# A change to a kernel

A Trainium2 kernel in raw Bass. Each change is traced through the code before it is run; then its result is given, and at the end why.

## The inputs

From the reference program:

~~~python
kernel_name = 'mk_conv_seq_d4_conv_nhwc256_r2_e030a0'
~~~

The reference program's inputs, by name, type and shape:

~~~text
x: float32 [4, 64, 128, 128]
L0_conv_w1: float32 [16, 64]
L0_conv_bn1_gamma: float32 [16]
L0_conv_bn1_beta: float32 [16]
L0_conv_bn1_mean: float32 [16]
L0_conv_bn1_var: float32 [16]
L0_conv_x_min: float32 [16, 4]
L0_conv_x_max: float32 [16, 4]
L0_conv_y_min: float32 [16, 4]
L0_conv_y_max: float32 [16, 4]
L0_conv_bn2_gamma: float32 [64]
L0_conv_bn2_beta: float32 [64]
L0_conv_bn2_mean: float32 [64]
L0_conv_bn2_var: float32 [64]
L1_conv_ln1_w: float32 [4, 64]
L1_conv_ln1_b: float32 [4, 64]
L1_conv_ln2_w: float32 [4, 64]
L1_conv_ln2_b: float32 [4, 64]
L1_conv_w1: float32 [4, 2, 64, 64]
L1_conv_w2: float32 [4, 2, 64, 64]
L1_conv_b1: float32 [4, 2, 64]
L1_conv_b2: float32 [4, 2, 64]
L1_conv_mlp_w1: float32 [4, 64, 256]
L1_conv_mlp_b1: float32 [4, 256]
L1_conv_mlp_w2: float32 [4, 256, 64]
L1_conv_mlp_b2: float32 [4, 64]
L2_conv_w1: float32 [16, 64]
L2_conv_bn1_gamma: float32 [16]
L2_conv_bn1_beta: float32 [16]
L2_conv_bn1_mean: float32 [16]
L2_conv_bn1_var: float32 [16]
L2_conv_x_min: float32 [16, 4]
L2_conv_x_max: float32 [16, 4]
L2_conv_y_min: float32 [16, 4]
L2_conv_y_max: float32 [16, 4]
L2_conv_bn2_gamma: float32 [64]
L2_conv_bn2_beta: float32 [64]
L2_conv_bn2_mean: float32 [64]
L2_conv_bn2_var: float32 [64]
L3_conv_w1: float32 [16, 64]
L3_conv_bn1_gamma: float32 [16]
L3_conv_bn1_beta: float32 [16]
L3_conv_bn1_mean: float32 [16]
L3_conv_bn1_var: float32 [16]
L3_conv_x_min: float32 [16, 4]
L3_conv_x_max: float32 [16, 4]
L3_conv_y_min: float32 [16, 4]
L3_conv_y_max: float32 [16, 4]
L3_conv_bn2_gamma: float32 [64]
L3_conv_bn2_beta: float32 [64]
L3_conv_bn2_mean: float32 [64]
L3_conv_bn2_var: float32 [64]
~~~

## The kernel

This version passes the check below. Parts that the changes do not touch are left out, as marked.

~~~python
from contextlib import ExitStack
import numpy as np
import concourse.bass as bass
from concourse import mybir
F32 = mybir.dt.float32
F16 = mybir.dt.float16
I32 = mybir.dt.int32
ALU = mybir.AluOpType
ACT = mybir.ActivationFunctionType
AX = mybir.AxisListType
P = 128
B, C = 4, 64
NB = 4
K = C // NB
HALF = P // 2
# ... lines 16 to 20 left out
BANK = 512
UNITS = 4 * B
RING = 8
U_ROWS = HALF // 4
U_CHUNKS = U_ROWS * P // BANK
# ... lines 26 to 29 left out
def constants():
# ... lines 31 to 37 left out
    out[DFT_H][HALF + 1:] = -np.sin(turn[HALF + 1:])
    out[DFT_HI] = np.cos(turn)
    out[DFT_HI][:, HALF + 1:] = np.sin(turn[:, HALF + 1:])
# ... lines 41 to 43 left out
    real[0], real[HALF] = 1 / P, np.cos(turn[HALF]) / P
    imag = -2 * np.sin(turn[1:HALF]) / P
    out[IDFT_E][:KW], out[IDFT_E][KW:] = real, imag
    out[IDFT_O][0], out[IDFT_O][HALF] = real[0], real[HALF]
    out[IDFT_O][1:HALF], out[IDFT_O][KW:] = -imag, real[1:HALF]
# ... lines 49 to 53 left out
def chain(eng, sem, count, ins):
    count[0] += 1
    ins.then_inc(sem, 1)
    eng.wait_ge(sem, count[0])
# ... lines 58 to 65 left out
def box_layer(nc, layer, const, w, turns, src, dst, zd, s_par, s_z_out):
    tag = f"box{layer}"
    par_before, z_before = layer * 16 * N_PAR, layer * 16 * UNITS // 4
    with ExitStack() as ctx:
        def sb(name, shape):
            return ctx.enter_context(nc.sbuf_tensor(f"{tag}_{name}", shape, F32))
# ... lines 72 to 75 left out
        banks = [psum(f"bank{i}") for i in range(8)]
# ... lines 77 to 92 left out
        raw = sb("raw", [P, 3, 4, NB, P])
# ... lines 94 to 101 left out
        s_step, s_sqrt, s_var = (sem(x) for x in ("step", "sqrt", "var"))
# ... lines 103 to 106 left out
        s_raw, s_clip, s_taps, s_bn2 = sem("raw"), sem("clip"), sem("taps"), sem("bn2")
# ... lines 108 to 123 left out
        def run(eng, group):
            group(0)
            with eng.Fori(1, GROUPS_K - 2) as i:
# ... lines 127 to 129 left out
        with nc.Block() as block:
# ... lines 131 to 175 left out
            def _(pool):
# ... lines 177 to 184 left out
                def store_unit(t):
                    b, part = divmod(t, UNITS // B)
                    pool.wait_ge((s_z_dve, s_z_act)[t % 2], t // 2 + 1)
                    to = zd[b].rearrange("k (t j r) q -> t j k (r q)", t=UNITS // B, j=2 * U_CHUNKS)[part]
                    pool.dma_start(to, zs[:, t % 4, :]).then_inc(s_z_out[t % 4], 16)
                def make_raw(i, u):
                    if not is_first_group(i):
                        pool.wait_ge(s_taps, i * 3 + u - 2)
                    for axis in range(2):
                        e = edges[:, axis, :, bass.ds((i * 3 + u) * NB, NB)]
                        d = delta[:, axis, None, None, :].broadcast_to([P, 2, NB, P])
                        ins = nc.gpsimd.tensor_tensor(raw[:, u, 2 * axis:2 * axis + 2], d,
                                                      e[:, :, :, None].broadcast_to([P, 2, NB, P]), ALU.add)
# ... lines 198 to 213 left out
            def _(dve):
                n = [0]
                V = nc.vector
                def make_taps(i, u, part):
                    k = i * 3 + u
                    r = raw[:, u].rearrange("p (a m) n i -> p a m (n i)", a=2)
                    if part == 0:
                        dve.wait_ge(s_raw, k + 1)
                        V.tensor_scalar(raw[:, u], raw[:, u], 0.0, 1.0, ALU.max, ALU.min).then_inc(s_clip, 1)
                    elif part == 1:
# ... lines 224 to 227 left out
                        V.tensor_tensor(taps[:, u].rearrange("p a n i -> p a (n i)"), r[:, :, 0], r[:, :, 1],
                                        ALU.subtract).then_inc(s_taps, 1)
                dve.wait_ge(s_par1, 16 * 4)
                V.memset(w1bd[:], 0.0)
                V.tensor_scalar(inv1[:], bn1r[:, 1, :], BN1_EPS, None, ALU.add).then_inc(s_var1, 1)
                dve.wait_ge(s_sqrt1, 1)
                chain(dve, s_step, n, V.reciprocal(inv1[:], inv1[:]))
                chain(dve, s_step, n, V.tensor_tensor(inv1[:], inv1[:], bn1r[:, 0, :], ALU.mult))
                for h in range(2):
                    V.tensor_tensor(w1bd[h * C:(h + 1) * C, h * K:(h + 1) * K], w1t[h * C:(h + 1) * C, :],
                                    inv1[h * C:(h + 1) * C, :], ALU.mult).then_inc(s_w1, 1)
                dve.wait_ge(s_par_c, 16 * 4)
                V.tensor_scalar(inv1c[:], bn1c[:, 0:1], BN1_EPS, None, ALU.add).then_inc(s_var, 1)
                dve.wait_ge(s_sqrt, 1)
                chain(dve, s_step, n, V.reciprocal(inv1c[:], inv1c[:]))
                chain(dve, s_step, n, V.tensor_tensor(inv1c[:], inv1c[:], bn1c[:, 1:2], ALU.mult))
                chain(dve, s_step, n, V.tensor_tensor(bias1[:, 0:1], inv1c[:], bn1c[:, 2:3], ALU.mult))
                V.tensor_tensor(bias1[:, 1:2], bn1c[:, 3:4], bias1[:, 0:1], ALU.subtract).then_inc(s_bias1, 1)
                def second_bn():
                    dve.wait_ge(s_par, par_before + 16 * N_PAR)
                    V.tensor_scalar(t2[:, 0, :], bn2[:, 3, :], BN2_EPS, None, ALU.add).then_inc(s_var, 1)
                    dve.wait_ge(s_sqrt, 2)
                    chain(dve, s_step, n, V.reciprocal(t2[:, 0, :], t2[:, 0, :]))
                    chain(dve, s_step, n, V.tensor_tensor(t2[:, 0, :], t2[:, 0, :], bn2[:, 0, :], ALU.mult))
                    V.tensor_tensor(bias2, t2[:, 0, :], bn2[:, 2, :], ALU.mult)
                    V.tensor_tensor(t2[:, 1, :], edges[:, 0, 0, :], edges[:, 0, 1, :], ALU.subtract)
                    chain(dve, s_step, n, V.tensor_tensor(t2[:, 2, :], edges[:, 1, 0, :], edges[:, 1, 1, :],
                                                          ALU.subtract))
                    V.tensor_tensor(bias2, bn2[:, 1, :], bias2, ALU.subtract)
                    chain(dve, s_step, n, V.tensor_tensor(t2[:, 1, :], t2[:, 1, :], t2[:, 2, :], ALU.mult))
                    chain(dve, s_step, n, V.reciprocal(t2[:, 2, :], t2[:, 1, :]))
                    V.tensor_tensor(scale2, t2[:, 0, :], t2[:, 2, :], ALU.mult).then_inc(s_bn2, 1)
                    dve.wait_ge(s_bn2, 1)
                dve.wait_ge(s_bias1, 1)
                for t in range(0, UNITS, 2):
# ... lines 263 to 265 left out
                    V.tensor_scalar(zs[:, t % 4, :], banks[z_banks[t % 4]][:], bias1[:, 1:2], None, ALU.add
# ... lines 267 to 277 left out
                def group(i):
                    for l in range(steps(i)):
# ... lines 280 to 285 left out
                        V.tensor_tensor(summed[:, l % 2], pre[:, l % 2], res, ALU.add).then_inc(s_sum, 1)
# ... lines 287 to 335 left out
            def _(pe):
                pe.wait_ge(s_w1, 2)
                for t in range(UNITS):
# ... lines 339 to 341 left out
                    for j in range(U_CHUNKS):
                        mm = nc.tensor.matmul(banks[z_banks[t % 4]][j * 2 * K:(j + 1) * 2 * K, :], w1bd[:],
                                              xc[:, t % RING, j * BANK:(j + 1) * BANK], start=True, stop=True)
                    mm.then_inc(s_z_mm, 1)
# ... lines 346 to 358 left out
                def second(i, l):
# ... lines 360 to 369 left out
                    for j in range(NB):
                        h, t = half1[:, l % 2, j, :], taps[:, u, 1, j, :]
                        mm = nc.tensor.matmul(banks[2 + l % 3][:, j * P:(j + 1) * P], t if turns else h,
                                              h if turns else t, start=True, stop=True)
                    mm.then_inc(s_f2, 1)
# ... lines 375 to 382 left out
        clear(nc, [s_par1, s_par_c, s_var1, s_sqrt1, s_w1, s_bias1, s_step, s_sqrt, s_var, s_z_mm, s_z_dve, s_z_act]
# ... lines 384 to 393 left out
HB = 8
BLOCKS = P // HB
SH = 2 * HB
LOADS = 4
POOL_SHARE = 20
INVERSES = HALF // HB
SETS = 4
ROOTS = SETS + 2
# ... lines 402 to 404 left out
UPPER_STRIPS = (7, 6, 5, 4)
def chunk(i):
    return 1 if i == 0 else 4
def first_kw(i):
    return HALF if i == 0 else 4 * (i - 1)
def block_row(q):
    return STRIP_ORDER[q // 2] * SH + q % 2 * HB
# ... lines 412 to 424 left out
def square_number(kind, k, u, last):
# ... lines 426 to 428 left out
    return order.index((kind, k, u))
def root_step(nc, dve, step, n, view, j):
    V = nc.vector
# ... lines 432 to 434 left out
    if j == 0:
        ins = V.scalar_tensor_tensor(out=v, in0=total, scalar=-1.0 / (C * C), in1=total, op0=ALU.mult, op1=ALU.mult)
    elif j == 1:
        ins = V.scalar_tensor_tensor(out=v, in0=total_sq, scalar=1.0 / C, in1=v, op0=ALU.mult, op1=ALU.add)
    elif j == 2:
        ins = V.tensor_scalar(v, v, 0.0, LN_EPS, ALU.max, ALU.add)
    elif j == 3:
        ins = V.tensor_scalar(r.bitcast(I32), v.bitcast(I32), 1, None, ALU.logical_shift_right)
    elif j == 4:
        ins = V.tensor_scalar(r.bitcast(I32), r.bitcast(I32), -1.0, float(RSQRT_GUESS), ALU.mult, ALU.add)
    elif j % 3 == 2:
        ins = V.tensor_tensor(total, r, r, ALU.mult)
    elif j % 3 == 0:
        ins = V.scalar_tensor_tensor(out=total, in0=total, scalar=-0.5, in1=v, op0=ALU.mult, op1=ALU.mult)
    else:
        ins = V.scalar_tensor_tensor(out=r, in0=total, scalar=1.5, in1=r, op0=ALU.add, op1=ALU.mult)
    n[0] += 1
    return ins.then_inc(step, 1)
def inverse_std(nc, dve, step, n, view, between={}):
    for j in range(ROOT_STEPS):
        root_step(nc, dve, step, n, view, j)
        if j in between:
            between[j]()
    dve.wait_ge(step, n[0])
def afno_layers(nc, const, w, src, dst):
    with ExitStack() as ctx:
        def sb(name, shape, dtype=F32):
            return ctx.enter_context(nc.sbuf_tensor(f"a_{name}", shape, dtype))
        def sem(name):
            s = ctx.enter_context(nc.semaphore(f"a_{name}"))
            sems.append(s)
            return s
        def psum(name, cols=BANK):
            return ctx.enter_context(nc.psum_tensor(f"a_{name}", [P, cols], F32))
        sems = []
        low_banks = [psum(f"bank{i}") for i in range(4)]
        wide = [psum(f"wide{i}", 2 * BANK) for i in range(2)]
        bank = [t[:] for t in low_banks] + [wide[i // 2][:, i % 2 * BANK:(i % 2 + 1) * BANK] for i in range(4)]
# ... lines 473 to 478 stand in the diff
        iy = flat.rearrange("p (h c) -> p h c", c=C)
        hidden = sb("hidden", [P, 2, HC, 2 * BANK])
        squares = hidden[:].rearrange("p r j (c h) -> p r (j c) h", h=P)
        delta = sb("delta", [P, 2, BANK])
# ... lines 483 to 489 stand in the diff
        mag = sb("mag", [P, 2, 4, 2, C])
        top = sb("top", [P, 2, 4, C])
        ends = sb("ends", [P, 2, 2, C])
        sums = sb("sums", [P, P, LOADS])
        whole = sb("whole", [P, 4, P])
        stat = sb("stat", [P, 4, ROOTS, 2, 2 * SH])
        ident, dft_w, dft_h, dft_hi, idft_e, idft_o, sym_e, sym_o, centre = (
            sb(n, [P, P]) for n in ("ident", "dft_w", "dft_h", "dft_hi", "idft_e", "idft_o", "sym_e", "sym_o", "centre"))
        mix1, mix1_s, mix1_fold, mix2 = (sb(n, [P, P]) for n in ("mix1", "mix1_s", "mix1_fold", "mix2"))
        mix1_b, mix1_b0 = sb("mix1_b", [P, 1]), sb("mix1_b0", [P, 1])
        mix2_b = sb("mix2_b", [P, 2, C])
        ln1 = sb("ln1", [P, 2])
        ln2 = sb("ln2", [P, 2])
        up, up_s, up_fold = (sb(n, [P, HID]) for n in ("up", "up_s", "up_fold"))
        up_b = sb("up_b", [P, 2 * HC])
        down = sb("down", [P, HC, C])
        down_b = sb("down_b", [P, 1])
        s_part, s_store = [sem(f"part{i}") for i in range(LOADS)], [sem(f"store{i}") for i in range(LOADS)]
        sems.clear()
        s_const, s_w_mix, s_w, s_sums, s_squares = (sem(n) for n in ("const", "w_mix", "w", "sums", "squares"))
        s_copied = [sem(f"copied{i}") for i in range(LOADS)]
        s_pe_sums, s_std, s_pool_std = sem("pe_sums"), sem("std"), sem("pool_std")
        s_step, s_act_step, s_pool_step = sem("step"), sem("act_step"), sem("pool_step")
        s_sq, s_sq_read, s_y, s_fold = sem("sq"), sem("sq_read"), sem("y"), sem("fold")
        s_wscaled, s_upscaled, s_wfold, s_wready = (sem(n) for n in ("wscaled", "upscaled", "wfold", "wready"))
        s_zero = sem("zero")
        s_fw, s_g_dve, s_g_act = sem("fw"), sem("g_dve"), sem("g_act")
        s_fh, s_xf, s_mix1, s_o1, s_mix2, s_o2 = (sem(n) for n in ("fh", "xf", "mix1", "o1", "mix2", "o2"))
        s_mag, s_top, s_masked = (sem(n) for n in ("mag", "top", "masked"))
        s_sym, s_ends = sem("sym"), sem("ends")
        s_ih, s_iy = sem("ih"), [sem("iy_dve"), sem("iy_act")]
        s_iw, s_odd, s_even, s_x, s_x_up = (sem(n) for n in ("iw", "odd", "even", "x", "x_up"))
        s_root = sem("root")
        s_y2, s_tr, s_yc, s_up, s_hid, s_down, s_delta, s_back, s_res = (
            sem(n) for n in ("y2", "tr", "yc", "up", "hid", "down", "delta", "back", "res"))
        def four(a):
            return a.rearrange("p (a b) -> p a b", a=4)
        def rows(a):
# ... lines 528 to 535 stand in the diff
            copy(g[HALF:P, 1:KW - 1, 0, cs], im[HALF:P])
            chain(eng, step, count, negate(g[HALF:P, :, 1, cs], re[HALF:P]))
            copy(g[0:HALF + 1, :, 0, cs], re[0:HALF + 1])
            return copy(g[0:HALF + 1, 1:KW - 1, 1, cs], im[0:HALF + 1])
        with nc.Block() as block:
            @block.sync
            def _(sp):
                for t, i in ((ident, IDENT), (dft_w, DFT_W), (dft_h, DFT_H), (dft_hi, DFT_HI), (idft_e, IDFT_E),
                             (idft_o, IDFT_O), (sym_e, SYM_E), (sym_o, SYM_O), (centre, CENTRE)):
                    sp.dma_start(t[:], const[i]).then_inc(s_const, 16)
                sp.wait_ge(s_const, 16 * 9)
        clear(nc, (s_const,))
        nc.all_engine_barrier()
        parts = [slice(i * C // LOADS, (i + 1) * C // LOADS) for i in range(LOADS)]
        STORE_ORDER = (2, 3, 0, 1)
        def image_in():
# ... lines 552 to 564 stand in the diff
                    for i, cs in enumerate(parts):
                        act.wait_ge(s_part[i], 16)
                        if i >= 2:
                            act.wait_ge(s_sums, i)
                        nc.scalar.activation(squares[:, i % 2], raw[:, cs, :], ACT.Square).then_inc(s_squares, 1)
                    for i in STORE_ORDER[1:]:
                        nc.scalar.activation(xt[:, parts[i], :], raw[:, parts[i], :], ACT.Copy).then_inc(s_copied[i], 1)
                @block.gpsimd
                def _(pool):
                    i = STORE_ORDER[0]
# ... lines 575 to 582 stand in the diff
                    fold_image(nc.gpsimd, slice(C - POOL_SHARE, C))
                @block.tensor
                def _(pe):
                    first, last = GROUPS // LOADS, GROUPS - 1
                    for i in range(first, GROUPS):
                        if i % (GROUPS // LOADS) == 0:
                            pe.wait_ge(s_part[i * LOADS // GROUPS], 16)
                        mm = nc.tensor.matmul(bank[0], ident[:], raw[:, 4 * i:4 * i + 4, :].rearrange("p c h -> p (c h)"),
                                              start=i == first, stop=i == last)
                    mm.then_inc(s_pe_sums, 1)
                @block.vector
                def _(dve):
                    n = [0]
                    V = nc.vector
                    dve.wait_ge(s_part[0], 16)
                    V.tensor_reduce(whole[:, 0, :], raw[:, parts[0], :].rearrange("p c h -> p h c"), AX.X, ALU.add
                                    ).then_inc(s_sums, 1)
                    for i in range(LOADS):
                        dve.wait_ge(s_squares, i + 1)
                        V.tensor_reduce(sums[:, :, i], squares[:, i % 2].rearrange("p c h -> p h c"), AX.X, ALU.add
                                        ).then_inc(s_sums, 1)
                    dve.wait_ge(s_pe_sums, 1)
                    chain(dve, s_step, n, V.tensor_reduce(whole[:, 2, :], four(bank[0]).rearrange("p a h -> p h a"),
                                                          AX.X, ALU.add))
                    dve.wait_ge(s_sums, LOADS + 1)
                    V.tensor_tensor(whole[:, 0, :], whole[:, 0, :], whole[:, 2, :], ALU.add)
                    chain(dve, s_step, n, V.tensor_reduce(whole[:, 1, :], sums[:], AX.X, ALU.add))
# ... lines 610 to 617 stand in the diff
            clear(nc, (*s_part, *s_store, *s_copied, s_squares, s_sums, s_pe_sums, s_std, s_pool_std, s_step))
            nc.all_engine_barrier()
        def afno_block(l, last):
            with nc.Block() as block:
                @block.sync
                def _(sp):
                    with nc.allow_non_contiguous_dma("small weights"):
                        loads = []
                        for t, n in ((mix1, "w1"), (mix2, "w2")):
                            for i in range(2):
                                for j in range(2):
                                    loads.append((t[i * C:(i + 1) * C, j * C:(j + 1) * C], w[n][l, (i + j) % 2]))
                        for t, n in ((ln1, "ln1"), (ln2, "ln2")):
                            for i in range(2):
                                loads.append((t[i * C:(i + 1) * C, 0:1],
                                              w[n + "_w"][l].rearrange("(c a) -> c a", a=1)))
                            loads.append((t[0:C, 1:2], w[n + "_b"][l].rearrange("(c a) -> c a", a=1)))
                        loads.append((mix1_b[:], w["b1"][l].rearrange("r (c a) -> (r c) a", a=1)))
                        loads.append((mix2_b[:].rearrange("p r c -> p (r c)"),
                                      w["b2"][l].rearrange("r c -> (r c)").partition_broadcast(P)))
                        for i in range(2):
                            loads.append((up[i * C:(i + 1) * C, :], w["mlp_w1"][l]))
                        loads.append((up_b[:, 0:HC], w["mlp_b1"][l].rearrange("(j p) -> p j", p=P)))
                        loads.append((down[:], w["mlp_w2"][l].rearrange("(j p) c -> p j c", p=P)))
                        for i in range(2):
                            loads.append((down_b[i * C:(i + 1) * C, :],
                                          w["mlp_b2"][l].rearrange("(c a) -> c a", a=1)))
                        assert len(loads) == N_WLOAD
                        for j, (o, i) in enumerate(loads):
                            sp.dma_start(o, i).then_inc(s_w_mix if j < N_WLOAD_MIX else s_w, 16)
                    if last:
                        sp.wait_ge(s_iw, INVERSES)
                        for i, cs in enumerate(parts):
                            sp.dma_start(raw[:, cs, :], src[(b + 1) % B][:, cs, :]).then_inc(s_part[i], 16)
# ... lines 652 to 655 left out
                def _(pool):
                    nc.gpsimd.memset(g[0:HALF, 0:KW:KW - 1, 1, :], 0.0)
                    nc.gpsimd.memset(g[HALF:P, 0:KW:KW - 1, 0, :], 0.0).then_inc(s_zero, 1)
                    G = nc.gpsimd
                    n = [0]
                    pool.wait_ge(s_w_mix, 16 * N_WLOAD_MIX)
                    G.tensor_scalar(mix2[C:P, 0:C], mix2[C:P, 0:C], -1.0, None, ALU.mult)
                    chain(pool, s_pool_step, n, G.tensor_scalar(mix1[C:P, 0:C], mix1[C:P, 0:C], -1.0, None, ALU.mult))
                    G.tensor_scalar(mix1_s[:], mix1[:], ln1[:, 0:1], None, ALU.mult).then_inc(s_wscaled, 1)
                    pool.wait_ge(s_w, 16 * (N_WLOAD - N_WLOAD_MIX))
                    G.tensor_scalar(up_s[:], up[:], ln2[:, 0:1], None, ALU.mult).then_inc(s_upscaled, 1)
                    pool.wait_ge(s_g_dve, GROUPS // 2)
                    pool.wait_ge(s_g_act, GROUPS // 2)
                    pool.wait_ge(s_upscaled, 1)
                    nc.gpsimd.memset(g[HALF:HALF + 1, 0:KW:KW - 1, 1, :], 0.0).then_inc(s_zero, 1)
                    for j in range(INVERSES):
                        pool.wait_ge(s_odd, j + 1)
                        pool.wait_ge(s_even, j + 1)
                        if j == 0:
                            G.tensor_tensor(x[:, HALF:HALF + 1], x[:, HALF:HALF + 1], odd[:, 0, HB - 1:HB], ALU.add)
                        low = P - HB - HB * j + 1
                        hs = slice(low, min(low + HB, P))
                        G.tensor_tensor(x[:, hs], x[:, hs], odd[:, j % 2, 0:hs.stop - hs.start], ALU.subtract
                                        ).then_inc(s_x_up, 1)
                    def normalise(q):
                        k, row = q // 4, block_row(q)
                        if q % 4 == 0:
                            pool.wait_ge(s_root, k + 1)
                        if q >= 2:
                            pool.wait_ge(s_tr, q - 1)
                        r = stat[:, 3, k, 0, q % 4 * HB:(q % 4 + 1) * HB]
                        G.tensor_tensor(rows(y2[:, q % 2]), x[:, row:row + HB], r[:, :, None].broadcast_to([P, HB, C]),
                                        ALU.mult).then_inc(s_y2, 1)
# ... lines 689 to 699 stand in the diff
                             ).then_inc(s_fold, 1)
                    normalise(0)
                    normalise(1)
                    for q in range(BLOCKS + 2):
                        if q + 2 < BLOCKS:
                            normalise(q + 2)
                        if not last:
                            if q % 4 in (2, 3) and 0 <= (q - 6) // 4 < SETS - 1:
                                next_y((q - 6) // 4, q % 4 - 2)
                            if q in (12, 16):
                                fold_strip(UPPER_STRIPS[q // 4 - 3], q // 2 - 2)
                    if not last:
                        next_y(SETS - 1, 0)
                        fold_strip(UPPER_STRIPS[2], 2 * SETS - 1)
                @block.vector
                def _(dve):
                    n = [0]
                    V = nc.vector
                    dve.wait_ge(s_zero, 1)
                    for i in range(0, GROUPS, 2):
                        dve.wait_ge(s_fw, i + 1)
                        copy_spectrum(i, V.tensor_copy, lambda o, a: V.tensor_scalar(o, a, -1.0, None, ALU.mult),
                                      dve, s_step, n).then_inc(s_g_dve, 1)
                    dve.wait_ge(s_wfold, 1)
                    V.tensor_copy(mix1_fold[:], bank[7][:, 0:P])
                    V.tensor_copy(up_fold[:], bank[6][:, 0:HID])
                    V.scalar_tensor_tensor(out=mix1_b0[:], in0=bank[5][:, 0:1], scalar=float(P), in1=mix1_b[:],
                                           op0=ALU.mult, op1=ALU.add)
                    V.tensor_tensor(up_b[:, HC:2 * HC], bank[5][:, 1:1 + HC], up_b[:, 0:HC], ALU.add
                                    ).then_inc(s_wready, 1)
                    def ends_ready():
                        dve.wait_ge(s_sym, 1)
                        V.tensor_copy(m1[:, :, 0:KW:KW - 1].rearrange("p c k -> p k c"),
                                      bank[0][:, 0:2 * C].rearrange("p (k c) -> p k c", k=2)).then_inc(s_ends, 1)
                    for t in range(2, N_CHUNK + 3):
                        j = t - 2
                        if 0 <= j < N_CHUNK:
# ... lines 737 to 741 left out
                            V.tensor_tensor(o2[:, j % 2, 0:k].rearrange("p k r c -> p k (r c)"),
                                            four(bank[6 + j % 2])[:, 0:k],
                                            mix2_b[:].rearrange("p r c -> p (r c)")[:, None, :
                                            ].broadcast_to([P, k, P]), ALU.add).then_inc(s_o2, 1)
                        j = t - 3
                        if 0 <= j < N_CHUNK:
# ... lines 748 to 753 left out
                            if j < 2:
                                lo = 1
                                ins = V.scalar_tensor_tensor(
                                    out=ends[:, 1 - j], in0=top[:, j % 2, 0:1].broadcast_to([P, 2, C]), scalar=THR,
                                    in1=o2[:, j % 2, 0], op0=ALU.is_gt, op1=ALU.mult)
                            if j > 0:
                                for r, col in ((0, kw), (1, HALF + kw)):
                                    ins = V.scalar_tensor_tensor(
                                        out=m1[:, :, col + lo:col + 4].rearrange("p c k -> p k c"),
                                        in0=top[:, j % 2, lo:4], scalar=THR, in1=o2[:, j % 2, lo:4, r],
                                        op0=ALU.is_gt, op1=ALU.mult)
# ... lines 765 to 767 left out
                    for i in range(0, GROUPS, 2):
                        dve.wait_ge(s_ih, i + 1)
                        V.tensor_copy(iy[:, :, 4 * i:4 * i + 4], four(bank[i % 4]).rearrange("p c h -> p h c")
                                      ).then_inc(s_iy[0], 1)
                    def first_residual(j):
                        ev, od = rows(bank[2 * (j % 4)]), rows(bank[2 * (j % 4) + 1])
                        here = slice(HB * j, HB * j + HB)
                        low = P - HB - HB * j + 1
                        mirror = slice(low, min(low + HB, P))
                        dve.wait_ge(s_iw, j + 1)
                        V.tensor_tensor(x[:, here], ev, x[:, here], ALU.add)
                        V.tensor_tensor(x[:, mirror], ev[:, ::-1][:, 0:mirror.stop - low], x[:, mirror], ALU.add
# ... lines 780 to 782 left out
                        if j == 0:
                            V.tensor_tensor(x[:, 1:HB], od[:, 0:HB - 1][:, ::-1], x[:, 1:HB], ALU.add).then_inc(s_x, 1)
                        else:
                            V.tensor_tensor(x[:, here], od[:, ::-1], x[:, here], ALU.add).then_inc(s_x, 1)
                    def second_residual(q):
                        row = block_row(q)
                        xb = x[:, row:row + HB]
                        to = y[:, :, row:row + HB].rearrange("p c h -> p h c") if last else xb
                        dve.wait_ge(s_back, q + 1)
                        V.tensor_tensor(to, rows(bank[1]), xb, ALU.add).then_inc(s_res, 1)
# ... lines 793 to 800 left out
                    def sum_up(kind, k, u):
                        t, slot = strip_of(k, u), k if kind == 1 else k + 2
                        wait_strip(kind, k, u)
                        V.tensor_reduce(stat[:, 0, slot, kind - 1, u * SH:(u + 1) * SH], x[:, t * SH:(t + 1) * SH],
                                        AX.X, ALU.add)
                    def sum_squares(kind, k, u):
                        slot, i = k if kind == 1 else k + 2, square_number(kind, k, u, last)
                        dve.wait_ge(s_sq, i + 1)
                        V.tensor_reduce(stat[:, 1, slot, kind - 1, u * SH:(u + 1) * SH], sq[:, i % 2], AX.X, ALU.add
                                        ).then_inc(s_sq_read, 1)
                        dve.wait_ge(s_sq_read, i + 1)
                    def roots(k, between={}):
                        lo, hi = (0 if k < SETS else 1), (2 if k >= 2 and not last else 1)
                        inverse_std(nc, dve, s_step, n, lambda q: stat[:, q, k, lo:hi, :], between)
                        dve.sem_inc(s_root, 1)
                    def both(kind, k, u):
                        sum_up(kind, k, u)
                        sum_squares(kind, k, u)
                    first_residual(0)
                    first_residual(1)
                    sum_up(1, 0, 0)
                    first_residual(2)
                    sum_squares(1, 0, 0)
                    first_residual(3)
                    both(1, 0, 1)
                    roots(0, {2: lambda: first_residual(4), 5: lambda: first_residual(5),
                              8: lambda: first_residual(6), 11: lambda: first_residual(7)})
                    for q in range(-1, BLOCKS + 2):
                        if q >= 2:
                            second_residual(q - 2)
                        for kind, k, u in sums_at(q, last):
                            both(kind, k, u)
                        if q % 4 == 1 and (q + 3) // 4 < (SETS if last else ROOTS):
                            roots((q + 3) // 4)
# ... lines 835 to 848 stand in the diff
                    act.wait_ge(s_zero, 1)
                    n = [0]
                    for i in range(1, GROUPS, 2):
                        act.wait_ge(s_fw, i + 1)
                        copy_spectrum(i, lambda o, a: A(o, a, ACT.Copy), lambda o, a: A(o, a, ACT.Copy, scale=-1.0),
                                      act, s_act_step, n).then_inc(s_g_act, 1)
                    for t in range(N_CHUNK + 3):
                        if t < N_CHUNK:
                            cols = chunk(t) * P
                            act.wait_ge(s_fh, t + 1)
                            if t >= 2:
                                act.wait_ge(s_mix1, t - 1)
                            A(xf[:, t % 2, 0:cols], bank[2 + t % 2][:, 0:cols], ACT.Copy).then_inc(s_xf, 1)
                        j = t - 1
                        if 0 <= j < N_CHUNK:
                            cols = chunk(j) * P
                            if j == 0:
                                act.wait_ge(s_wready, 1)
                            act.wait_ge(s_mix1, j + 1)
                            if j >= 2:
                                act.wait_ge(s_mix2, j - 1)
                            first = 0
                            if j == 1:
                                A(o1[:, 1, 0:1], bank[5][:, 0:1], ACT.Relu, bias=mix1_b0[:])
                                first = 1
                            A(o1[:, j % 2, first:cols], bank[4 + j % 2][:, first:cols], ACT.Relu, bias=mix1_b[:]
                              ).then_inc(s_o1, 1)
                        j = t - 2
                        if 0 <= j < N_CHUNK:
                            k = chunk(j)
                            act.wait_ge(s_o2, j + 1)
                            if j >= 2:
                                act.wait_ge(s_top, j - 1)
                            A(mag[:, j % 2, 0:k], o2[:, j % 2, 0:k], ACT.Abs).then_inc(s_mag, 1)
                    for i in range(1, GROUPS, 2):
                        act.wait_ge(s_ih, i + 1)
                        A(iy[:, :, 4 * i:4 * i + 4], four(bank[i % 4]).rearrange("p c h -> p h c"), ACT.Copy
                          ).then_inc(s_iy[1], 1)
                    def odd_part(j):
# ... lines 888 to 890 left out
                        A(odd[:, j % 2].rearrange("p h c -> p (h c)"), bank[2 * (j % 4) + 1], ACT.Copy).then_inc(s_odd, 1)
                    def square(kind, k, u):
# ... lines 893 to 901 left out
                        A(sq[:, i % 2], x[:, t * SH:(t + 1) * SH], ACT.Square).then_inc(s_sq, 1)
                    def transposed(q):
                        act.wait_ge(s_tr, q + 1)
                        if q >= 2:
                            act.wait_ge(s_up, HC * (q - 1))
                        A(yc[:, q % 2], bank[2], ACT.Copy).then_inc(s_yc, 1)
                    for j in range(INVERSES):
                        odd_part(j)
                        if j == 2:
                            square(1, 0, 0)
                        if j == 5:
                            square(1, 0, 1)
                    for kind, k, u in sums_at(-1, last):
                        square(kind, k, u)
                    transposed(0)
                    for q in range(BLOCKS + 2):
                        if q < BLOCKS:
                            for j in range(HC):
                                act.wait_ge(s_up, HC * q + j + 1)
                                if q >= 2 and j == 0:
                                    act.wait_ge(s_down, q - 1)
                                A(hidden[:, q % 2, j], wide[j][:], ACT.Gelu, bias=up_b[:, HC + j:HC + j + 1]
                                  ).then_inc(s_hid, 1)
                        for kind, k, u in sums_at(q, last):
                            square(kind, k, u)
                        if q + 1 < BLOCKS:
                            transposed(q + 1)
                        if 0 <= q - 1 < BLOCKS:
                            act.wait_ge(s_down, q)
                            if q >= 3:
                                act.wait_ge(s_back, q - 2)
                            A(delta[:, (q - 1) % 2], bank[3], ACT.Identity, bias=down_b[:]).then_inc(s_delta, 1)
                @block.tensor
                def _(pe):
                    M = nc.tensor.matmul
                    for i in range(GROUPS):
# ... lines 938 to 944 stand in the diff
                    M(bank[7][:, 0:P], centre[:], mix1_s[:], start=True, stop=True)
                    M(bank[5][:, 0:1], mix1[0:C, :], ln1[0:C, 1:2], start=True, stop=True)
                    pe.wait_ge(s_w, 16 * (N_WLOAD - N_WLOAD_MIX))
                    for j in range(HC):
                        M(bank[5][:, 1 + j:2 + j], up[0:C, j * P:(j + 1) * P], ln2[0:C, 1:2], start=True, stop=True)
                    pe.wait_ge(s_upscaled, 1)
                    M(bank[6][:, 0:HID], centre[:], up_s[:], start=True, stop=True).then_inc(s_wfold, 1)
                    for i in range(N_CHUNK + 2):
                        if i < N_CHUNK:
                            if i == 0:
                                pe.wait_ge(s_g_dve, GROUPS // 2)
                                pe.wait_ge(s_g_act, GROUPS // 2)
                                pe.wait_ge(s_zero, 2)
                            if i >= 2:
                                pe.wait_ge(s_xf, i - 1)
                            for k in range(chunk(i)):
                                mm = M(bank[2 + i % 2][:, k * P:(k + 1) * P],
                                       g[:, first_kw(i) + k].rearrange("p r c -> p (r c)"), dft_h[:], start=True,
                                       stop=True)
                            mm.then_inc(s_fh, 1)
                        j = i - 1
                        if 0 <= j < N_CHUNK:
                            if j == 0:
                                pe.wait_ge(s_wready, 1)
                            pe.wait_ge(s_xf, j + 1)
                            if j >= 2:
                                pe.wait_ge(s_o1, j - 1)
                            cols = chunk(j) * P
                            M(bank[4 + j % 2][:, 0:cols], mix1_fold[:], xf[:, j % 2, 0:cols], start=True, stop=True
                              ).then_inc(s_mix1, 1)
                        j = i - 2
                        if 0 <= j < N_CHUNK:
                            pe.wait_ge(s_o1, j + 1)
                            if j >= 2:
                                pe.wait_ge(s_o2, j - 1)
                            for k in range(chunk(j)):
                                mm = M(bank[6 + j % 2][:, k * P:(k + 1) * P], o1[:, j % 2, k * P:(k + 1) * P],
                                       mix2[:], start=True, stop=True)
                            mm.then_inc(s_mix2, 1)
                        if i == 8:
                            pe.wait_ge(s_masked, 2)
                            M(bank[0][:, 0:2 * C], sym_e[:], ends[:, :, 0, :], start=True, stop=False)
                            M(bank[0][:, 0:2 * C], sym_o[:], ends[:, :, 1, :], start=False, stop=True
# ... lines 988 to 990 left out
                    for i in range(GROUPS):
                        if i >= 4:
                            pe.wait_ge(s_iy[i % 2], i // 2 - 1)
                        for c in range(4):
                            mm = M(bank[i % 4][:, c * P:(c + 1) * P], m1[:, 4 * i + c, :], dft_hi[:], start=True,
                                   stop=True)
                        mm.then_inc(s_ih, 1)
                    pe.wait_ge(s_iy[0], GROUPS // 2)
                    pe.wait_ge(s_iy[1], GROUPS // 2)
                    def inverse(j):
                        if j >= 4:
                            pe.wait_ge(s_x, j - 3)
                        ev, od = bank[2 * (j % 4)], bank[2 * (j % 4) + 1]
                        low = P - HB - HB * j + 1
                        M(ev, idft_e[:], iy[:, HB * j:HB * j + HB], start=True, stop=True)
                        if j == 0:
                            M(od[:, (HB - 1) * C:], idft_e[:], iy[:, HALF:HALF + 1], start=True, stop=True)
                        high = min(low + HB, P)
                        M(od[:, 0:(high - low) * C], idft_o[:], iy[:, low:high], start=True, stop=True).then_inc(s_iw, 1)
                    def turn(q):
# ... lines 1011 to 1013 left out
                        for h in range(HB // 2):
                            mm = nc.tensor.transpose(bank[2][:, h * P:(h + 1) * P], y2[:, q % 2, h * P:(h + 1) * P],
                                                     ident[:])
                        mm.then_inc(s_tr, 1)
                    def mlp_up(q):
                        pe.wait_ge(s_yc, q + 1)
                        for j in range(HC):
                            if q >= 1:
                                pe.wait_ge(s_hid, HC * (q - 1) + j + 1)
                            for half in range(2):
                                cs = slice(half * C, (half + 1) * C)
                                mm = M(wide[j][:, half * BANK:(half + 1) * BANK], up_fold[cs, j * P:(j + 1) * P],
                                       yc[cs, q % 2], start=True, stop=True)
                            mm.then_inc(s_up, 1)
                    def mlp_down(q):
# ... lines 1029 to 1031 left out
                        for j in range(HC):
                            for half in range(2):
                                mm = M(bank[3][half * C:(half + 1) * C, :], down[:, j, :],
                                       hidden[:, q % 2, j, half * BANK:(half + 1) * BANK], start=j == 0, stop=j == HC - 1)
                        mm.then_inc(s_down, 1)
                    def turn_back(q):
# ... lines 1038 to 1040 left out
                        for k in range(HB // 2):
                            mm = nc.tensor.transpose(bank[1][:, k * P:(k + 1) * P],
                                                     delta[:, q % 2, k * P:(k + 1) * P], ident[:])
                        mm.then_inc(s_back, 1)
# ... lines 1045 to 1059 left out
        with nc.Block() as block:
            @block.sync
            def _(sp):
                for i, cs in enumerate(parts):
                    sp.dma_start(raw[:, cs, :], src[0][:, cs, :]).then_inc(s_part[i], 16)
# ... lines 1065 to 1070 left out
        with nc.Block() as block:
            @block.sync
            def _(sp):
                for i in range(LOADS):
# ... lines 1075 to 1084 left out
def build(nc, ins, out):
# ... lines 1086 to 1094 left out
    def from_turned(t):
        return {"pcq": lambda b: t[b], "half": lambda b, h: t[b, h * HALF:(h + 1) * HALF].rearrange("w c h -> c w h")}
    with nc.semaphore("par") as s_par, ExitStack() as ctx:
        s_z_out = [ctx.enter_context(nc.semaphore(f"z_out{i}")) for i in range(4)]
        box_layer(nc, 0, const, edges(part["L0_conv"], "x", "y"), True,
                  {"pcq": lambda b: x[b].rearrange("c h w -> h c w"), "half": lambda b, h: x[b, :, h * HALF:(h + 1) * HALF]},
# ... lines 1101 to 1119 left out
~~~

## The check

Each version is built for the chip and then run in the instruction-level simulator with its race detector on. The run must end, and the outputs must be finite and agree with the reference within bounds. A version can fail by a data race, a semaphore race, a deadlock, NaN or inf, wrong values, a read of memory that it has not written, or a refusal by the build. The simulator fills memory that was never written with NaN and refuses most reads of bytes that still belong to an earlier tile.

## Change 1, to the kernel above

~~~diff
--- before.py
+++ after.py
@@ -473,6 +473,7 @@
         x = sb("x", [P, P, C])
         y = sb("y", [P, C, P])
         m1 = y
+        folded = y[:].rearrange("p c h -> p (c h)").rearrange("p (h c) -> p h c", c=C)
         g = sb("g", [P, KW, 2, C])
         flat = g[:].rearrange("p k r c -> p (k r c)")[:, 0:C * P]
         raw = flat.rearrange("p (c h) -> p c h", c=C)
@@ -483,7 +484,7 @@
         y2, yc = sb("y2", [P, 2, BANK]), sb("yc", [P, 2, BANK])
         sq = sb("sq", [P, 2, SH, C])
         odd = sb("odd", [P, 2, HB, C])
-        upper = sb("upper", [P, 2, C, SH])
+        upper = sb("upper", [P, 2, SH, C])
         xf = sb("xf", [P, 2, BANK])
         o1 = sb("o1", [P, 2, BANK])
         o2 = sb("o2", [P, 2, 4, 2, C])
@@ -528,8 +529,8 @@
             return a.rearrange("p (h c) -> p h c", c=C)
         def fold(eng, cs, upper_rows, temp):
             mirrored = slice(P - upper_rows.start, P - upper_rows.stop, -1)
-            eng.tensor_tensor(y[:, cs, upper_rows], y[:, cs, mirrored], temp, ALU.subtract)
-            return eng.tensor_tensor(y[:, cs, mirrored], y[:, cs, mirrored], temp, ALU.add)
+            eng.tensor_tensor(folded[:, upper_rows, cs], folded[:, mirrored, cs], temp, ALU.subtract)
+            return eng.tensor_tensor(folded[:, mirrored, cs], folded[:, mirrored, cs], temp, ALU.add)
         def copy_spectrum(i, copy, negate, eng, step, count):
             ps, cs = four(bank[i % 4]), slice(4 * i, 4 * i + 4)
             re, im = ps[:, :, 0:KW].rearrange("p c k -> p k c"), ps[:, :, KW:P].rearrange("p c k -> p k c")
@@ -552,13 +553,13 @@
             lower, higher = slice(0, HALF + 1), slice(HALF + 1, P)
             xt = x[:].rearrange("p h c -> p c h")
             def normalised(eng, cs):
-                for rs, to in ((lower, y), (higher, raw)):
+                for rs, to in ((lower, folded.rearrange("p h c -> p c h")), (higher, raw)):
                     ins = eng.tensor_tensor(
                         to[:, cs, rs], raw[:, cs, rs],
                         whole[:, 3, None, rs].broadcast_to([P, cs.stop - cs.start, rs.stop - rs.start]), ALU.mult)
                 return ins
             def fold_image(eng, cs):
-                fold(eng, cs, higher, raw[:, cs, higher])
+                fold(eng, cs, higher, raw[:, cs, higher].rearrange("p c h -> p h c"))
             with nc.Block() as block:
                 @block.scalar
                 def _(act):
@@ -575,8 +576,9 @@
                     pool.wait_ge(s_part[i], 16)
                     nc.gpsimd.tensor_copy(xt[:, parts[i], :], raw[:, parts[i], :]).then_inc(s_copied[i], 1)
                     pool.wait_ge(s_std, 1)
-                    for i in (2, 3):
-                        pool.wait_ge(s_copied[i], 1)
+                    for i in range(LOADS):
+                        if i >= 2:
+                            pool.wait_ge(s_copied[i], 1)
                         pool.wait_ge(s_store[i], 16)
                     normalised(nc.gpsimd, slice(C - POOL_SHARE, C)).then_inc(s_pool_std, 1)
                     pool.wait_ge(s_pool_std, 1)
@@ -610,8 +612,9 @@
                     inverse_std(nc, dve, s_step, n, lambda q: whole[:, q, :])
                     dve.sem_inc(s_std, 1)
                     mine = slice(0, C - POOL_SHARE)
-                    for i in range(3):
-                        dve.wait_ge(s_copied[i], 1)
+                    for i in range(LOADS):
+                        if i < 3:
+                            dve.wait_ge(s_copied[i], 1)
                         dve.wait_ge(s_store[i], 16)
                     chain(dve, s_step, n, normalised(V, mine))
                     fold_image(V, mine)
@@ -689,11 +692,10 @@
                     def next_y(k, u):
                         t = strip_of(k, u)
                         hs = slice(t * SH, (t + 1) * SH)
-                        std = stat[:, 3, k + 2, 1, u * SH:(u + 1) * SH][:, None, :]
+                        std = stat[:, 3, k + 2, 1, u * SH:(u + 1) * SH][:, :, None]
                         pool.wait_ge(s_root, k + 3)
-                        to = upper[:, UPPER_STRIPS.index(t) % 2] if t in UPPER_STRIPS else y[:, :, hs]
-                        G.tensor_tensor(to, x[:, hs].rearrange("p h c -> p c h"), std.broadcast_to([P, C, SH]), ALU.mult
-                                        ).then_inc(s_y, 1)
+                        to = upper[:, UPPER_STRIPS.index(t) % 2] if t in UPPER_STRIPS else folded[:, hs]
+                        G.tensor_tensor(to, x[:, hs], std.broadcast_to([P, SH, C]), ALU.mult).then_inc(s_y, 1)
                     def fold_strip(t, done):
                         pool.wait_ge(s_y, done)
                         fold(G, slice(0, C), slice(t * SH, (t + 1) * SH), upper[:, UPPER_STRIPS.index(t) % 2]
@@ -835,14 +837,14 @@
                     if not last:
                         t = strip_of(SETS - 1, 1)
                         hs = slice(t * SH, (t + 1) * SH)
-                        std = stat[:, 3, ROOTS - 1, 1, SH:2 * SH][:, None, :]
+                        std = stat[:, 3, ROOTS - 1, 1, SH:2 * SH][:, :, None]
                         dve.wait_ge(s_y, 2 * SETS - 2)
                         dve.wait_ge(s_fold, 2)
-                        V.tensor_tensor(y[:, :, HALF:HALF + 1], x[:, HALF:HALF + 1].rearrange("p h c -> p c h"),
-                                        std[:, :, 0:1].broadcast_to([P, C, 1]), ALU.mult)
-                        chain(dve, s_step, n, V.tensor_tensor(
-                            upper[:, 1], x[:, hs].rearrange("p h c -> p c h"), std.broadcast_to([P, C, SH]), ALU.mult))
-                        fold(V, slice(0, C), slice(hs.start + 1, hs.stop), upper[:, 1, :, 1:])
+                        V.tensor_tensor(folded[:, HALF:HALF + 1], x[:, HALF:HALF + 1],
+                                        std[:, 0:1].broadcast_to([P, 1, C]), ALU.mult)
+                        chain(dve, s_step, n, V.tensor_tensor(upper[:, 1], x[:, hs], std.broadcast_to([P, SH, C]),
+                                                              ALU.mult))
+                        fold(V, slice(0, C), slice(hs.start + 1, hs.stop), upper[:, 1, 1:])
                 @block.scalar
                 def _(act):
                     A = nc.scalar.activation
@@ -938,7 +940,7 @@
                         if i >= 4:
                             pe.wait_ge((s_g_dve, s_g_act)[i % 2], i // 2 - 1)
                         for c in range(4):
-                            mm = M(bank[i % 4][:, c * P:(c + 1) * P], y[:, 4 * i + c, :], dft_w[:], start=True,
+                            mm = M(bank[i % 4][:, c * P:(c + 1) * P], folded[:, :, 4 * i + c], dft_w[:], start=True,
                                    stop=True)
                         mm.then_inc(s_fw, 1)
                     pe.wait_ge(s_wscaled, 1)
~~~

### Trace

1. Hunks in order.
   - Hunk 1 adds `folded`, a [P, 128, 64] view of the bytes of `y` ([P, 64, 128] fp32).
   - Hunk 2 turns `upper` from [P, 2, C, SH] to [P, 2, SH, C].
   - Hunk 3 makes `fold` index `folded[:, rows, cs]`.
   - Hunk 4 makes `normalised` write the lower rows into `folded` seen as p c h, and makes `fold_image` pass `raw` rearranged to p h c.
   - Hunk 5: Pool waits for all four `s_store` instead of 2 and 3; `s_copied` stays 2 and 3.
   - Hunk 6: DVE waits for all four `s_store` instead of 0 to 2; `s_copied` stays 0 to 2.
   - Hunk 7: `next_y` uses std as [P, 16, 1] and writes `upper` or `folded[:, hs]`.
   - Hunk 8: the DVE tail (row 64, strip 4, its fold) takes the same layout.
   - Hunk 9: the forward matmul takes `folded[:, :, 4 * i + c]` as its stationary operand.

2. The view. Flattened `y` has 64*128 = 8192 elements per partition, split as h=128, c=64, so (h, c) sits at element 64h + c. The base is an AP from `y[:]`, and `flat` is already built by the same kind of rearrange, so the later `.rearrange` and indexing apply. The bytes of one channel's old row now hold two rows of 64 channels, so every y-layout access near a folded-layout access needs a look.

3. Who writes and reads as folded? The forward matmul reads all (h, c). For the first block of an image, `normalised` writes rows 0..64 and `fold` writes 65..127. For later blocks, `next_y` writes the lower strips, DVE writes row 64, and folds write the upper rows. Each of these writers is converted. Does any unconverted writer feed the matmul? `second_residual` writes `y[:, :, row:row + HB]` only `if last`, and `next_y` runs only `if not last`. The value left by the last block is the image to be stored, in c h order, as before. No layout mix is found in the printed lines.

4. Shapes in the image fold. `higher` is 65..127, so `mirrored = slice(63, 0, -1)`, which is 63..1, 63 rows. On DVE, cs is 0:44: `folded[:, 65:128, 0:44]` is [P, 63, 44], and temp `raw[:, 0:44, 65:128]` rearranged is [P, 63, 44]. Pool has 44:64, giving [P, 63, 20]. For `normalised`, `to[:, cs, rs]` is [P, 44, 65] with element steps 1 and 64; `raw` and the broadcast `whole` are [P, 44, 65]. All agree.

5. Stores of the previous image against the new writes. Part i of a store reads `y[:, 16i:16i+16, :]`, elements 2048i to 2048i+2047, which are folded rows 32i to 32i+31 for every channel. DVE's write of rows 0..64 touches the bytes of parts 0, 1 and 2; its fold of rows 65..127 reaches parts 2 and 3. Pool's write, for its own channels, touches all four too. So the old waits (DVE 0..2, Pool 2 and 3) leave out parts that are now touched, and Pool's would be short. The new loops: DVE `for i in range(LOADS): ... dve.wait_ge(s_store[i], 16)`, and Pool the same. Each precedes `normalised`, so the race closes there.

6. Could the added waits hang, or be met ambiguously? The old code already waited for `s_store[0..2]` on DVE and `[2..3]` on Pool in each `image_in`, so each of the four must reach 16 per pass. The lines issuing the stores are left out. What DVE and Pool do after the waits increments only `s_step` and `s_pool_std`, and the printed waits on those are the engines' own. `s_store` is cleared after the Block ends, and both waiters sit inside it.

7. `s_copied` and `raw`. `normalised` overwrites `raw[:, cs, 65:128]`; raw keeps its c h layout. DVE channels 0..43 lie in parts 0, 1, 2, and `if i < 3` keeps exactly those. Pool channels 44..63 lie in parts 2 and 3, and `if i >= 2` keeps those. PE's and ACT's other reads of raw precede `s_std` through `s_pe_sums` and `s_sums`. Closed.

8. DVE and Pool now interleave inside `folded` (channels 0..43 and 44..63 of each row). The byte sets are disjoint: element 64h + c with c below or from 44. A comparable channel interleave already occurs in `xt[:, parts[i], :]`, written by ACT and Pool into x's h c order with nothing between them. Is there a read across the split? Both folds stay in their own cs. On each engine `fold` follows a wait on its own `normalised`, by `chain` or `s_pool_std`, so its reads are ordered.

9. `next_y` by hand. std `stat[:, 3, k + 2, 1, u*16:(u+1)*16][:, :, None]` is [P, 16, 1], broadcast to [P, 16, 64]. `x[:, hs]` is [P, 16, 64]; `upper[:, idx]` and `folded[:, hs]` are [P, 16, 64]. The scale varies with h, as it should: before, it was broadcast along c with h last.

10. Strip folds. Strip 7: rows 112..127, mirrored slice(16, 0, -1), 16 rows; temp `upper[:, 0]` [P, 16, 64]. Strip 5: rows 80..95, mirrored 48..33. The DVE tail: `slice(65, 80)`, mirrored 63..49, 15 rows; temp `upper[:, 1, 1:]` [P, 15, 64]. Row 64: `std[:, 0:1]` is [P, 1, 1], broadcast to [P, 1, 64], against `folded[:, 64:65]` of the same shape. Row pairing is the old one.

11. Could the Pool's last fold collide with the DVE tail? Pool touches rows 80..95 and 33..48; DVE touches 64, 65..79 and 49..63. Rows are now contiguous 256-byte runs, and none is shared. DVE reads strip 3 after `s_y` >= 6 and overwrites `upper[:, 1]` after `s_fold` >= 2, meaning strips 7 and 6 are folded. Those counts are not altered, and dependencies by row are the same as before. `strip_of` is left out, but unchanged.

12. `m1 = y` overlaps `folded`. DVE writes m1 after it has waited for `s_fw` up to 15 and for the chunk products, which need `s_g_act` of all groups, including group 16; so all forward reads are finished. Later, `next_y` overwrites m1's bytes after `s_root`; the roots follow `first_residual`, which waits for `s_iw`, and those matmuls follow every `s_ih` through `s_iy`. These orders cover the whole tile, so the new layout does not weaken them.

13. Matmul operand. `folded[:, :, 4i + c]` is 128 partitions by 128 elements at step 64, last index 63 at i=15, c=3; its span is 127*64 + 63 = 8191, inside the tile. The operand takes its partitions from dim 0, and step 64 fits the 16-bit step that the Trainium skill's SBUF page states. For fp32 no fast weight load applies, so the step costs at most time. The product still contracts over p with h as output rows. The builder's own checks on a strided stationary operand are not shown.

14. Space and engines. `upper` keeps its size and `folded` adds none. All SBUF operands of the changed DVE instructions start at partition 0, so the quadrant hang has no case. No PSUM access of Pool is added.

15. Weighing. The riskiest new access is the image-in write into `folded`, which crosses all four stored parts; `s_store[i]` for `range(LOADS)` on both engines closes it. The strided stationary operand is second and looks legal. No fault has been found, so the forecast is that the version will pass.

Verdict before the run: it passes the check (chance of passing: 91 in 100).

### Result

The version passed the check. It also gave the right result on a Trainium2 chip.

## Why change 1 passed

A near version failed with a data race:

~~~text
RaceCondition: Single-core race (core 0)
WRITE(a_y) without proper synchronization with prior op READ(a_y) that updates a_store0 to 16, but this WRITE only waited on a_store0 >= 0 since its last clear or decrement (16 increments before that are not counted). The prior op is SDMA packets on HWDGE queue of SP (qSPDynamicHW) engines 0,1,2,3,4,5,6,7,8,9,10,11,12,13,14,15 (#290 on engine 0).
[cut]
~~~

From that version to this one:

~~~diff
--- before.py
+++ after.py
@@ -577,6 +577,7 @@
                     nc.gpsimd.tensor_copy(xt[:, parts[i], :], raw[:, parts[i], :]).then_inc(s_copied[i], 1)
                     pool.wait_ge(s_std, 1)
-                    for i in (2, 3):
-                        pool.wait_ge(s_copied[i], 1)
+                    for i in range(LOADS):
+                        if i >= 2:
+                            pool.wait_ge(s_copied[i], 1)
                         pool.wait_ge(s_store[i], 16)
                     normalised(nc.gpsimd, slice(C - POOL_SHARE, C)).then_inc(s_pool_std, 1)
@@ -612,6 +613,7 @@
                     dve.sem_inc(s_std, 1)
                     mine = slice(0, C - POOL_SHARE)
-                    for i in range(3):
-                        dve.wait_ge(s_copied[i], 1)
+                    for i in range(LOADS):
+                        if i < 3:
+                            dve.wait_ge(s_copied[i], 1)
                         dve.wait_ge(s_store[i], 16)
                     chain(dve, s_step, n, normalised(V, mine))
~~~

The riskiest place is the first write into `folded` in `image_in`, while the previous image's stores still read `y`. The diff makes `folded` a view with element 64h + c, where `y` has 128c + h. A store part of 16 channels of `y` covers 2048 elements, which are 32 rows of `folded` across every channel. DVE's channels 0 to 43 and Pool's 44 to 63 therefore each touch the bytes of all four parts: rows 0 to 64 by `normalised`, rows 65 to 127 by `fold`.

What keeps it right is `for i in range(LOADS):` with `pool.wait_ge(s_store[i], 16)` and `dve.wait_ge(s_store[i], 16)`, ahead of `normalised` on both engines. The near version kept `for i in (2, 3):` on Pool and `for i in range(3):` on DVE. Its message reports a WRITE of `a_y` that waited only on `a_store0 >= 0` against the store DMA's READ. Pool was the engine with no wait on `s_store[0]`, so the write is likely Pool's `normalised`; the message does not name it. DVE lacked a wait on `s_store[3]` itself, but in `STORE_ORDER` that store comes before 0 and 1, whose semaphores it waited for; the uncut part of the message does not show that pair.

The rule comes from the message and the code: a write over bytes that a DMA reads must be ordered after that read, as a wait on that DMA's semaphore does.

The trace in hindsight. Step 5 decided it: it counted that each engine's writes reach all four stored parts and named the two old wait lists as leaving parts out, which the near run confirms for `a_store0`.

Step 12 says "after it has waited for `s_fw` up to 15". DVE's loop `for i in range(0, GROUPS, 2)` waits `s_fw` at i + 1, so with the 16 groups implied by 64 channels in fours its last wait is 15; the number holds, and ACT's waits cover 16. 

The run settles step 13's doubt about the stride-64 stationary operand, on the simulator and on the chip, and step 6's doubt about the unprinted store lines. Steps 6 and 11 leaned on left-out lines (the stores, `strip_of`) and said so; step 5's 16 channels per store also rest on the left-out store lines, by way of `parts`, and it did not say so.

To carry over. When a buffer's layout is changed by a view over the same bytes, recount which DMA parts each engine's writes now overlap, and check that each engine's waits before its first write cover every one of those parts' DMAs.
